# A change to a kernel

A Trainium2 kernel in raw Bass for eight cores. Each change is traced through the code before it is run; then its result is given, and at the end why.

## The inputs

The reference program's inputs, by name, type and shape, before any split over the cores:

~~~text
dense_ctx: float32 [1024, 16]
ids: int32 [1024, 32]
tbl_0: float32 [12500, 64]
tbl_1: float32 [125000, 64]
tbl_2: float32 [1250, 64]
tbl_3: float32 [125000, 64]
tbl_4: float32 [125000, 64]
tbl_5: float32 [1000, 64]
tbl_6: float32 [1250, 64]
tbl_7: float32 [1000, 64]
tbl_8: float32 [1250, 64]
tbl_9: float32 [1250, 64]
tbl_10: float32 [12500, 64]
tbl_11: float32 [1000, 64]
tbl_12: float32 [1000, 64]
tbl_13: float32 [1000, 64]
tbl_14: float32 [12500, 64]
tbl_15: float32 [1250, 64]
tbl_16: float32 [12500, 64]
tbl_17: float32 [1250, 64]
tbl_18: float32 [1250, 64]
tbl_19: float32 [1250, 64]
tbl_20: float32 [1250, 64]
tbl_21: float32 [12500, 64]
tbl_22: float32 [12500, 64]
tbl_23: float32 [1000, 64]
tbl_24: float32 [1000, 64]
tbl_25: float32 [12500, 64]
tbl_26: float32 [1000, 64]
tbl_27: float32 [1000, 64]
tbl_28: float32 [1000, 64]
tbl_29: float32 [1250, 64]
tbl_30: float32 [1250, 64]
tbl_31: float32 [1000, 64]
W_top1: float32 [208, 512]
b_top1: float32 [512]
W_top2: float32 [512, 256]
b_top2: float32 [256]
W_top3: float32 [256, 1]
L0_rec_w0: float32 [128, 1024]
L0_rec_b0: float32 [128]
L0_rec_w1: float32 [128, 2048]
L0_rec_b1: float32 [128]
~~~

## The kernel

This version passes the check below. Parts that the changes do not touch are left out, as marked.

~~~python
from contextlib import ExitStack
import numpy as np
import concourse.bass as bass
from concourse import mybir
F32 = mybir.dt.float32
F32R = mybir.dt.float32r
I32 = mybir.dt.int32
ALU = mybir.AluOpType
ACT = mybir.ActivationFunctionType
AXIS = mybir.AxisListType
CORES = 8
P = 128
FIELDS = 32
DIM = 64
HID = 64
DIRECT = 64
OUT = HID + DIRECT
N = 512
SPT = N // DIM
HALF = FIELDS // 2
GATHERS = FIELDS * SPT // P
X_ROWS = 2 * FIELDS
GROUPS = P // FIELDS
RIGHTS = FIELDS // GROUPS
UNIT = RIGHTS // 2
LEFTS = HID // FIELDS
PLAIN = (0, 0)
SPLIT = ((0, UNIT), (1, 0), (1, UNIT))
NSPLIT = len(SPLIT)
PLAINS = UNIT // 2
MIXED = UNIT - PLAINS
FIRST = 1
OTHERS = slice(0, NSPLIT, 2)
LEFT0_STEP = 4
X_SLOTS = 3
OTHER_SLOTS = 2
STACK_SLOTS = 2
PAIR_TILES = 2
ALONE = 2 * PAIR_TILES
ALONE_EARLY = 2
SETS = ((2, 3, 4), (5, 6, 7))
SET_AT = (2, 8)
PAIR_ROWS = HALF * PAIR_TILES
STACK = 3 * PAIR_ROWS
EARLY_GATHERS = 12
EARLY_WRITES = 8
KIND_ALONE = UNIT
KIND_STACK = UNIT + 1
FIRST_KINDS = UNIT + 1
KINDS = FIRST_KINDS + PAIR_TILES
def build(nc, ids, table, spreads, w0_pairs, w0_stacks, w1_blocks, W_top1, W_top2, columns, dense, out):
    S = dense.shape[1]
    DENSE = dense.shape[0]
    TILES = S // SPT
    H1, H2 = W_top1.shape[1], W_top2.shape[1]
    M1, M2 = H1 // P, H2 // P
    LOW = DIRECT + DENSE
    assert FIELDS * 2 == HID == DIM and HALF * SPT == P and TILES % PAIR_TILES == 0
    assert M1 == 2 * LEFTS and M2 == 2 and LOW <= P and TILES > EARLY_GATHERS > EARLY_WRITES
    x_dram = nc.dram_tensor("x_rows", (TILES, X_ROWS, N), F32, kind="Internal").ap()
    with ExitStack() as ctx:
        def sb(name, shape, dt=F32):
            return ctx.enter_context(nc.sbuf_tensor(name, shape, dt))
        def ps(name, shape):
            return ctx.enter_context(nc.psum_tensor(name, shape, F32))
        def sem(name):
            return ctx.enter_context(nc.semaphore(name))
        id_base = sb("id_base", [P, GATHERS * TILES + GATHERS], I32)
        table_rows = sb("table_rows", [P, GATHERS * TILES], I32)
        rows = sb("rows", [P, TILES, GATHERS, DIM])
        xrot = sb("xrot", [P, X_SLOTS, RIGHTS, N])
        xoth = sb("xoth", [P, OTHER_SLOTS, N])
        x32 = sb("x32", [FIELDS, N])
        turns = sb("turns", [FIELDS, 1 + UNIT, P])
        xlow = sb("xlow", [P, N])
        xhigh = sb("xhigh", [P, N])
        z0 = sb("z0", [P, UNIT, N])
        za = sb("za", [P, 2, N])
        zq = sb("zq", [P, N])
        zqh = sb("zqh", [P, N], F32R)
        zql = sb("zql", [P, N], F32R)
        zps = sb("zps", [P, STACK_SLOTS, N], F32R)
# ... lines 83 to 90 left out
        w0 = sb("w0", [P, KINDS, OUT])
# ... lines 92 to 97 left out
        cols = sb("cols", [P, columns.shape[1]])
# ... lines 99 to 105 left out
        flat_rows = rows[:, :, :, :].rearrange("p t g d -> p (t g d)")
        wA = flat_rows[:, 0:2 * H1].rearrange("p (k n) -> p k n", k=2)
        wB = flat_rows[:, 2 * H1:2 * H1 + M1 * H2].rearrange("p (m n) -> p m n", m=M1)
        bias0 = cols[:, 0:1]
        bias1 = cols[:, 1:2]
        biasA = cols[:, 2:2 + M1]
        biasB = cols[:, 2 + M1:2 + M1 + M2]
        wC = cols[:, 2 + M1 + M2:2 + M1 + 2 * M2]
        y0 = ps("y0", [P, N])
        other = ps("other", [P, N])
        y1 = ps("y1", [P, 2, N])
        topA = ps("topA", [P, LEFTS + MIXED, N])
        left = topA[:, 0:LEFTS, :]
        spread = [y1[:, 0, :], y1[:, 1, :]] + [topA[:, LEFTS + m, :] for m in range(2)]
        zm = topA[:, LEFTS:LEFTS + MIXED, :]
        ids_in = sem("ids_in")
        rows_known = sem("rows_known")
        gathered = [sem(f"gathered{t}") for t in range(TILES)]
        x_written = [sem(f"x_written{t}") for t in range(TILES)]
        w0_in = sem("w0_in")
        cols_in = sem("cols_in")
# ... lines 127 to 134 left out
        w1_high = sem("w1_high")
        w1_low = sem("w1_low")
        spreads_in = sem("spreads_in")
        x32_in = sem("x32_in")
        x_spread = sem("x_spread")
        x_copied = sem("x_copied")
        x_first_in = [sem(f"x_first_in{s}") for s in range(X_SLOTS)]
        x_second_in = [sem(f"x_second_in{s}") for s in range(X_SLOTS)]
        other_in = [sem(f"other_in{s}") for s in range(OTHER_SLOTS)]
        other_ready = sem("other_ready")
        alone_in = [sem(f"alone_in{t}") for t in range(ALONE)]
        alone_made = sem("alone_made")
        alone_late_made = sem("alone_late_made")
# ... lines 148 to 153 left out
        z0_made = sem("z0_made")
# ... lines 155 to 158 left out
        l0_done = sem("l0_done")
# ... lines 160 to 166 left out
        w1m_low = sem("w1m_low")
# ... lines 168 to 180 left out
        X_LOADS = GROUPS * 16
        OTHER_LOADS = GROUPS * 16
        STACK_LOADS = 3 * 16
        LEFT_PARTS = (2, 4)
        LOWER, UPPER = range(GROUPS // 2), range(GROUPS // 2, GROUPS)
        LAST = TILES - 1
        block = ctx.enter_context(nc.Block())
        def at_least(eng, s, value):
            if value > 0:
                eng.wait_ge(s, value)
        def view(ap, offset, dims):
            return bass.AP(ap.tensor, ap.offset + offset, [list(ap.ap[0])] + [list(d) for d in dims])
        def x_rows(t, row, dims):
            return bass.AP(x_dram.tensor, x_dram.offset + (t * X_ROWS + row) * N, [list(d) for d in dims])
        def set_pairs_before(k):
            return sum(len(s) for s in SETS[:k])
        def first_loads(t):
            return (t // X_SLOTS + (1 if t % X_SLOTS else 0)) * X_LOADS
        def second_loads(t):
            return (t // X_SLOTS + 1) * X_LOADS
        def load_x(eng, t, halves, groups=range(GROUPS)):
            s = t % X_SLOTS
            for h in halves:
                for g in groups:
                    src = x_rows(t, RIGHTS * g + UNIT * h, [[N, FIELDS], [1, UNIT * N]])
                    eng.dma_start(
                        xrot[FIELDS * g:FIELDS * (g + 1), s, UNIT * h:UNIT * (h + 1), :].rearrange("p j n -> p (j n)"),
                        src).then_inc((x_second_in if h else x_first_in)[s], 16)
        def load_x32(eng, g):
            mine = slice(HALF * g, HALF * (g + 1))
            eng.dma_start(x32[mine, :].rearrange("f (s d) -> f s d", d=DIM), rows[:, 0, g, :]).then_inc(x32_in, 16)
        def other_loads(t):
            return (t // OTHER_SLOTS + t % OTHER_SLOTS) * OTHER_LOADS
        def load_alone(eng, t):
            g = FIELDS * t
            for part, row in ((xlow, 0), (xhigh, HALF)):
                eng.dma_start(part[g:g + FIELDS, :],
                              x_rows(t, row, [[N, FIELDS], [1, N]])).then_inc(alone_in[t], 16)
        def write_x(eng, t, copy):
            dst = x_rows(t, copy * FIELDS, [[DIM, P], [HALF * N, GATHERS], [1, DIM]])
            eng.dma_start(dst, rows[:, t, :, :]).then_inc(x_written[t], 16)
        def load_other(eng, t, groups=range(GROUPS)):
            for g in groups:
                eng.dma_start(xoth[FIELDS * g:FIELDS * (g + 1), t % OTHER_SLOTS, :],
                              x_rows(t, LEFT0_STEP * g, [[N, FIELDS], [1, N]])).then_inc(other_in[t % OTHER_SLOTS], 16)
        @block.gpsimd
        def _(pool):
            pool.wait_ge(ids_in, 16)
            nc.gpsimd.tensor_tensor(
                table_rows[:].rearrange("p (t g) -> p t g", g=GATHERS),
                id_base[:, 0:GATHERS * TILES].rearrange("p (t g) -> p t g", g=GATHERS),
                view(id_base[:], GATHERS * TILES, [[0, TILES], [1, GATHERS]]),
                ALU.add).then_inc(rows_known, 1)
            pool.wait_ge(rows_known, 1)
            def gather(t, g):
                n = GATHERS * t + g
                pool.indirect_dma_start(
                    out=rows[:, t, g, :], out_offset=None, in_=table,
                    in_offset=bass.IndirectOffsetOnAxis(ap=table_rows[:, n:n + 1], axis=0),
                ).then_inc(gathered[t], 16)
            def low1(i, t):
                pool.wait_ge(z_high[i], t + 1)
                at_least(pool, low_done[i], t)
                nc.gpsimd.tensor_tensor(zl[:, i, :, :], z[:, i, :, :], zh[:, i, :, :].bitcast(F32),
                                        ALU.subtract).then_inc(z_low[i], 1)
            def products_alone_late():
                for t in range(ALONE):
                    pool.wait_ge(alone_in[t], 32)
                nc.gpsimd.tensor_tensor(za[:, 1, :], xlow[:], xhigh[:], ALU.mult).then_inc(alone_late_made, 1)
            def products_set(k):
                pool.wait_ge(set_in, 32 * set_pairs_before(k + 1))
                if k:
                    pool.wait_ge(set_high, k)
                    pool.wait_ge(set_low, k)
                mine = slice(0, PAIR_ROWS * len(SETS[k]))
                nc.gpsimd.tensor_tensor(zq[mine, :], xlow[mine, :], xhigh[mine, :], ALU.mult).then_inc(set_made, 1)
            def low_set(k):
                pool.wait_ge(set_high, k + 1)
                if k:
                    for s in range(STACK_SLOTS):
                        used = [n for n in range(SETS[0][0], SETS[k][0]) if n % STACK_SLOTS == s]
                        pool.wait_ge(stack_in[s], len(used) * STACK_LOADS)
                mine = slice(0, PAIR_ROWS * len(SETS[k]))
                nc.gpsimd.tensor_tensor(zql[mine, :], zq[mine, :], zqh[mine, :].bitcast(F32),
                                        ALU.subtract).then_inc(set_low, 1)
            for t in range(EARLY_GATHERS):
                for g in range(GATHERS):
                    gather(t, g)
            pool.wait_ge(alone_made, ALONE_EARLY)
            low1(FIRST, 0)
            gather(EARLY_GATHERS, 0)
            low1(0, 0)
            gather(EARLY_GATHERS, 1)
            products_alone_late()
            low1(2, 0)
            for t in range(1, TILES):
                if t in SET_AT:
                    products_set(SET_AT.index(t))
                low1(0, t)
                if t + EARLY_GATHERS < TILES:
                    gather(t + EARLY_GATHERS, 0)
                if t in SET_AT:
                    low_set(SET_AT.index(t))
                if t < LAST:
                    low1(1, t)
                if t + EARLY_GATHERS < TILES:
                    gather(t + EARLY_GATHERS, 1)
                if t < LAST:
                    low1(2, t)
        @block.sync
        def _(sp):
            sp.dma_start(id_base[:], ids).then_inc(ids_in, 16)
            def load_set(k):
                for m, n in enumerate(SETS[k]):
                    g = PAIR_ROWS * m
                    both = [[N, HALF], [X_ROWS * N, PAIR_TILES], [1, N]]
                    sp.dma_start(xlow[g:g + PAIR_ROWS, :], x_rows(PAIR_TILES * n, 0, both)).then_inc(set_in, 16)
                    sp.dma_start(xhigh[g:g + PAIR_ROWS, :], x_rows(PAIR_TILES * n, HALF, both)).then_inc(set_in, 16)
            def stack_pair(n):
                k = next(k for k, s in enumerate(SETS) if n in s)
                g = PAIR_ROWS * SETS[k].index(n)
                s = n % STACK_SLOTS
                sp.wait_ge(set_high, k + 1)
                sp.wait_ge(set_low, k + 1)
                if n > SETS[0][0] + 1:
                    sp.wait_ge(l0_done, PAIR_TILES * (n - 1))
                for part, source in enumerate((zqh, zqh, zql)):
                    sp.dma_start(zps[PAIR_ROWS * part:PAIR_ROWS * (part + 1), s, :].bitcast(F32),
                                 source[g:g + PAIR_ROWS, :].bitcast(F32)).then_inc(stack_in[s], 16)
            sp.wait_ge(gathered[0], 16 * GATHERS)
            load_x32(sp, 0)
            for copy in range(2):
                write_x(sp, 0, copy)
            sp.wait_ge(gathered[1], 16 * GATHERS)
            for copy in range(2):
                write_x(sp, 1, copy)
            sp.wait_ge(x_written[0], 32)
            load_alone(sp, 0)
            load_x(sp, 0, [1])
            sp.wait_ge(x_written[1], 32)
            load_other(sp, 1)
            load_alone(sp, 1)
            load_x(sp, 1, [0])
            for t in range(2, 4):
                sp.wait_ge(gathered[t], 16 * GATHERS)
                for copy in range(2):
                    write_x(sp, t, copy)
            load_x(sp, 1, [1])
            sp.wait_ge(x_written[2], 32)
            load_other(sp, 2)
            load_alone(sp, 2)
            sp.wait_ge(x_written[3], 32)
            load_alone(sp, 3)
            load_x(sp, 2, range(2))
            for t in range(4, EARLY_WRITES):
                sp.wait_ge(gathered[t], 16 * GATHERS)
                for copy in range(2):
                    write_x(sp, t, copy)
            for t in range(TILES):
                if t + EARLY_WRITES < TILES:
                    sp.wait_ge(gathered[t + EARLY_WRITES], 16 * GATHERS)
                    for copy in range(2):
                        write_x(sp, t + EARLY_WRITES, copy)
                if t + 1 in SET_AT:
                    k = SET_AT.index(t + 1)
                    for m in SETS[k]:
                        for u in range(PAIR_TILES * m, PAIR_TILES * (m + 1)):
                            sp.wait_ge(x_written[u], 32)
                    if k:
                        sp.wait_ge(set_made, k)
                    else:
                        sp.wait_ge(alone_made, ALONE_EARLY)
                        sp.wait_ge(alone_late_made, 1)
                    load_set(k)
                n = t // PAIR_TILES + 1
                if t % PAIR_TILES == 0 and ALONE <= PAIR_TILES * n < TILES:
                    stack_pair(n)
                if t + X_SLOTS < TILES:
                    u = t + X_SLOTS
                    sp.wait_ge(x_written[u], 32)
                    sp.wait_ge(other_ready, u - OTHER_SLOTS + 1)
                    load_other(sp, u)
                    sp.wait_ge(plain_made, t + 1)
# ... lines 364 to 380 left out
        def _(act):
            def place_other(t):
                act.wait_ge(other_in[t % OTHER_SLOTS], other_loads(t))
                act.wait_ge(z0_made, UNIT * t)
                nc.scalar.activation(other[:], xoth[:, t % OTHER_SLOTS, :], ACT.Copy).then_inc(other_ready, 1)
            def hidden_out(t, i):
                act.wait_ge(l0_done, t + 1)
                if i == 0:
                    at_least(act, plain_made, t)
                    at_least(act, mixed_made, t)
                    at_least(act, z_made[0], t)
                else:
                    at_least(act, z_made[1], t)
                    at_least(act, z_made[2], t)
                pieces = ((0, 0, HID), (HID, 0, HID)) if i == 0 else tuple(
                    (FIELDS * g, FIELDS * (1 - g % 2), FIELDS) for g in range(GROUPS))
                for dst, h, n in pieces:
                    nc.scalar.activation(left[dst:dst + n, i, :], y0[DIRECT + h:DIRECT + h + n, :], ACT.Relu,
                                         bias=bias0[DIRECT + h:DIRECT + h + n, :]).then_inc(left_ready[i], 1)
            def direct_out(t):
                act.wait_ge(l0_done, t + 1)
                nc.scalar.activation(y0[0:DIRECT, :], y0[0:DIRECT, :], ACT.Relu,
                                     bias=bias0[0:DIRECT, :]).then_inc(direct_relu, 1)
            def last_out(t):
                act.wait_ge(low_done[NSPLIT - 1], t + 1)
                nc.scalar.activation(y1[:, t % 2, :], y1[:, t % 2, :], ACT.Relu, bias=bias1).then_inc(last_relu, 1)
            def round1(i, t):
                act.wait_ge(z_made[i], t + 1)
                at_least(act, high_done[i], t)
                at_least(act, z_low[i], t)
                nc.scalar.activation(zh[:, i, :, :], z[:, i, :, :], ACT.Copy).then_inc(z_high[i], 1)
            def round_mixed(t):
                act.wait_ge(mixed_made, t + 1)
                at_least(act, mixed_high_done, t)
                at_least(act, mixed_low, t)
                nc.scalar.activation(zmh[:], zm, ACT.Copy).then_inc(mixed_high, 1)
            def round_set(k):
                act.wait_ge(set_made, k + 1)
                if k:
                    for s in range(STACK_SLOTS):
                        used = [n for n in range(SETS[0][0], SETS[k][0]) if n % STACK_SLOTS == s]
                        act.wait_ge(stack_in[s], len(used) * STACK_LOADS)
                rows_of = slice(0, PAIR_ROWS * len(SETS[k]))
                nc.scalar.activation(zqh[rows_of, :], zq[rows_of, :], ACT.Copy).then_inc(set_high, 1)
            act.dma_start(turns[:], spreads).then_inc(spreads_in, 16)
            act.wait_ge(ids_in, 16)
            nc.scalar.activation(hB[:, 0, 0:1], id_base[:, 0:1].bitcast(F32), ACT.Copy)
            act.dma_start(w0_ab, w0_pairs).then_inc(w0_in, 16)
            act.wait_ge(gathered[0], 16 * GATHERS)
            load_x32(act, 1)
            act.dma_start(w1p[:], w1_blocks[:, 0, :, :]).then_inc(w1p_in, 16)
            act.dma_start(cols[:], columns).then_inc(cols_in, 16)
            act.dma_start(w1s[:, FIRST, :, :], w1_blocks[:, 1 + FIRST, :, :]).then_inc(w1_in[0], 16)
            act.dma_start(w0_st, w0_stacks).then_inc(w0_stack_in, 16)
            act.dma_start(w1s[:, OTHERS, :, :], w1_blocks[:, 1 + OTHERS.start:1 + OTHERS.stop:OTHERS.step, :, :]).then_inc(w1_in[1], 16)
            for j in range(UNIT):
                act.wait_ge(x_spread, j + 1)
                nc.scalar.activation(xrot[:, 0, j, :], spread[j], ACT.Copy).then_inc(x_copied, 1)
            act.wait_ge(w1p_in, 16)
            nc.scalar.activation(w1mh[:], w1p[:, PLAINS:UNIT, :], ACT.Copy).then_inc(w1m_high, 1)
            act.wait_ge(w1_in[0], 16)
            nc.scalar.activation(w1h[:, FIRST, :, :], w1s[:, FIRST, :, :], ACT.Copy).then_inc(w1_high, 1)
            act.wait_ge(stack_folded, 1)
            nc.scalar.activation(wp[0:STACK, :, :], w0[0:STACK, KIND_STACK:KINDS, :], ACT.Copy).then_inc(wp_high, 1)
            act.wait_ge(w1_in[1], 16)
            nc.scalar.activation(w1h[:, OTHERS, :, :], w1s[:, OTHERS, :, :], ACT.Copy).then_inc(w1_high, 1)
            act.wait_ge(cols_in, 16)
            hidden_out(0, 0)
            place_other(1)
            direct_out(0)
            hidden_out(0, 1)
            round_mixed(0)
            round1(FIRST, 0)
            round1(0, 0)
# ... lines 455 to 458 left out
            hidden_out(1, 1)
            for t in range(1, TILES):
                round1(0, t)
                if t in SET_AT:
                    round_set(SET_AT.index(t))
                round1(1, t)
                round_mixed(t)
                if t + 2 < TILES:
                    place_other(t + 2)
                round1(2, t)
                if t + 1 < TILES:
                    direct_out(t + 1)
                    hidden_out(t + 1, 0)
                    hidden_out(t + 1, 1)
# ... lines 473 to 482 left out
            act.wait_ge(y_mm, 1)
            nc.scalar.activation(yrow[0:1, :], y1[0:1, 0, 0:S], ACT.Copy).then_inc(y_ready, 1)
        @block.vector
        def _(dve):
            def low_weights(units, n):
                dve.wait_ge(w1_high, n)
                nc.vector.tensor_tensor(w1l[:, units, :, :], w1s[:, units, :, :], w1h[:, units, :, :].bitcast(F32),
                                        ALU.subtract).then_inc(w1_low, 1)
            def low_stack():
                dve.wait_ge(wp_high, 1)
                mine = slice(PAIR_ROWS, 2 * PAIR_ROWS)
                nc.vector.tensor_tensor(wp[mine, :, :], w0[mine, KIND_STACK:KINDS, :], wp[mine, :, :].bitcast(F32),
                                        ALU.subtract).then_inc(wp_low, 1)
            def products_alone(t):
                dve.wait_ge(alone_in[t], 32)
                mine = slice(FIELDS * t, FIELDS * (t + 1))
                nc.vector.tensor_tensor(za[mine, 0, :], xlow[mine, :], xhigh[mine, :], ALU.mult).then_inc(alone_made, 1)
            def products0_start():
                dve.wait_ge(other_ready, 1)
                for j in range(UNIT):
                    dve.wait_ge(x_copied, j + 1)
                    nc.vector.tensor_tensor(z0[:, j, :], other[:], xrot[:, 0, j, :], ALU.mult).then_inc(z0_made, 1)
            def products0(t):
                s = t % X_SLOTS
                dve.wait_ge(x_first_in[s], first_loads(t))
                dve.wait_ge(other_ready, t + 1)
                dve.wait_ge(l0_done, t)
                nc.vector.tensor_tensor(z0[:], view(other[:], 0, [[0, UNIT], [1, N]]), xrot[:, s, 0:UNIT, :],
                                        ALU.mult).then_inc(z0_made, UNIT)
            def operands(unit, t):
                i, first = unit
                s = t % X_SLOTS
                dve.wait_ge(left_ready[i], (t + 1) * LEFT_PARTS[i])
                if first:
                    dve.wait_ge(x_second_in[s], second_loads(t))
                elif t:
                    dve.wait_ge(x_first_in[s], first_loads(t))
                else:
                    dve.wait_ge(x_copied, UNIT)
                return view(left[:, i, :], 0, [[0, UNIT], [1, N]]), xrot[:, s, first:first + UNIT, :]
            def products_plain(t):
                hidden, x = operands(PLAIN, t)
                at_least(dve, plain_done, t)
                nc.vector.tensor_tensor(zp[:], hidden[:, 0:PLAINS, :], x[:, 0:PLAINS, :], ALU.mult).then_inc(plain_made, 1)
            def products_mixed(t):
                hidden, x = operands(PLAIN, t)
                at_least(dve, mixed_low, t)
                nc.vector.tensor_tensor(zm, hidden[:, PLAINS:UNIT, :], x[:, PLAINS:UNIT, :],
                                        ALU.mult).then_inc(mixed_made, 1)
            def low_mixed(t):
                dve.wait_ge(mixed_high, t + 1)
                at_least(dve, mixed_low_done, t)
                nc.vector.tensor_tensor(zml[:], zm, zmh[:].bitcast(F32), ALU.subtract).then_inc(mixed_low, 1)
            def products1(i, t):
                hidden, x = operands(SPLIT[i], t)
                at_least(dve, z_low[i], t)
                nc.vector.tensor_tensor(z[:, i, :, :], hidden, x, ALU.mult).then_inc(z_made[i], 1)
            def low1(i, t):
                dve.wait_ge(z_high[i], t + 1)
                at_least(dve, low_done[i], t)
                nc.vector.tensor_tensor(zl[:, i, :, :], z[:, i, :, :], zh[:, i, :, :].bitcast(F32),
                                        ALU.subtract).then_inc(z_low[i], 1)
            def sum_direct(t):
                dve.wait_ge(direct_relu, t + 1)
                nc.vector.reduce_sum(sum_low[0:DIRECT, t * SPT:(t + 1) * SPT],
                                     y0[0:DIRECT, :].rearrange("p (a d) -> p a d", d=DIM),
                                     axis=AXIS.X).then_inc(direct_summed, 1)
            def sum_last(t):
                dve.wait_ge(last_relu, t + 1)
                nc.vector.reduce_sum(sum_high[:, t * SPT:(t + 1) * SPT],
                                     y1[:, t % 2, :].rearrange("p (a d) -> p a d", d=DIM),
                                     axis=AXIS.X).then_inc(last_summed, 1)
            dve.wait_ge(w0_in, 16)
            nc.vector.tensor_tensor(w0[:, 0:FIRST_KINDS, :], w0_ab[:, 0, :, :], w0_ab[:, 1, :, :], ALU.add).then_inc(w0_folded, 1)
            dve.wait_ge(w0_folded, 1)
            nc.vector.tensor_copy(w0[0:FIELDS, 0, :], w0_ab[0:FIELDS, 0, 0, :]).then_inc(w0_folded, 1)
            products0_start()
            products_alone(0)
            dve.wait_ge(w1m_high, 1)
            nc.vector.tensor_tensor(w1ml[:], w1p[:, PLAINS:UNIT, :], w1mh[:].bitcast(F32), ALU.subtract).then_inc(w1m_low, 1)
            low_weights(FIRST, 1)
            dve.wait_ge(w0_stack_in, 16)
            nc.vector.tensor_tensor(w0[:, KIND_STACK:KINDS, :], w0_st[:, 0, :, :], w0_st[:, 1, :, :],
                                    ALU.add).then_inc(stack_folded, 1)
            low_stack()
            low_weights(OTHERS, 2)
            products_plain(0)
            products0(1)
            products_alone(1)
            sum_direct(0)
            products_mixed(0)
            products1(FIRST, 0)
            low_mixed(0)
            products1(0, 0)
            dve.wait_ge(w1_low, 2)
            products1(2, 0)
            for t in range(1, TILES):
# ... lines 580 to 594 left out
            for m in range(1, M1, 2):
                dve.wait_ge(hA_mm, m + 1)
                nc.vector.tensor_scalar(hA[:, m, :], topA[:, m, 0:S], biasA[:, m:m + 1], 0.0, op0=ALU.add,
                                        op1=ALU.max).then_inc(hA_ready[1], 1)
        @block.tensor
        def _(pe):
            def layer0(t):
                if t:
                    for i in range(LEFTS):
                        pe.wait_ge(left_ready[i], t * LEFT_PARTS[i])
                    pe.wait_ge(direct_summed, t)
                for j in range(UNIT):
                    pe.wait_ge(z0_made, UNIT * t + j + 1)
                    nc.tensor.matmul(y0[:], w0[:, j, :], z0[:, j, :], start=(j == 0), stop=False)
                if t < ALONE:
                    late = t >= ALONE_EARLY
                    if late:
                        pe.wait_ge(alone_late_made, 1)
                    else:
                        pe.wait_ge(alone_made, t + 1)
                    mine = slice(FIELDS * t, FIELDS * t + HALF)
                    mm = nc.tensor.matmul(y0[:], w0[mine, KIND_ALONE, :], za[mine, 1 if late else 0, :],
                                          start=False, stop=True)
                else:
                    n = t // PAIR_TILES
                    s = n % STACK_SLOTS
                    pe.wait_ge(stack_in[s], len([m for m in range(SETS[0][0], n + 1) if m % STACK_SLOTS == s]) * STACK_LOADS)
                    mm = nc.tensor.matmul(y0[:], wp[0:STACK, t % PAIR_TILES, :], zps[0:STACK, s, :], start=False, stop=True)
                mm.then_inc(l0_done, 1)
            def layer1_plain(t):
                at_least(pe, last_summed, t - 1)
                pe.wait_ge(plain_made, t + 1)
                for j in range(PLAINS):
                    mm = nc.tensor.matmul(y1[:, t % 2, :], w1p[:, j, :], zp[:, j, :], start=(j == 0), stop=False)
                mm.then_inc(plain_done, 1)
            def mixed_highs(t):
                pe.wait_ge(mixed_high, t + 1)
                for j in range(MIXED):
                    for w in (w1mh, w1ml):
                        mm = nc.tensor.matmul(y1[:, t % 2, :], w[:, j, :], zmh[:, j, :], start=False, stop=False)
                mm.then_inc(mixed_high_done, 1)
            def mixed_lows(t):
                pe.wait_ge(mixed_low, t + 1)
                for j in range(MIXED):
                    mm = nc.tensor.matmul(y1[:, t % 2, :], w1mh[:, j, :], zml[:, j, :], start=False, stop=False)
                mm.then_inc(mixed_low_done, 1)
            def layer1_high(i, t):
                pe.wait_ge(z_high[i], t + 1)
                for j in range(UNIT):
                    for w in (w1h, w1l):
                        mm = nc.tensor.matmul(y1[:, t % 2, :], w[:, i, j, :], zh[:, i, j, :], start=False, stop=False)
                mm.then_inc(high_done[i], 1)
            def layer1_low(i, t):
                pe.wait_ge(z_low[i], t + 1)
                for j in range(UNIT):
                    mm = nc.tensor.matmul(y1[:, t % 2, :], w1h[:, i, j, :], zl[:, i, j, :], start=False,
                                          stop=(i == NSPLIT - 1 and j == UNIT - 1))
                mm.then_inc(low_done[i], 1)
            def spread_x():
                nc.tensor.matmul(other[:], turns[:, 0, :], x32[:],
                                 start=True, stop=True).then_inc(other_ready, 1)
                for j in range(UNIT):
                    nc.tensor.matmul(spread[j], turns[:, 1 + j, :], x32[:],
                                     start=True, stop=True).then_inc(x_spread, 1)
            pe.wait_ge(spreads_in, 16)
            pe.wait_ge(x32_in, GATHERS * 16)
            spread_x()
            pe.wait_ge(w0_folded, 2)
            layer0(0)
            pe.wait_ge(w1p_in, 16)
            layer1_plain(0)
            layer0(1)
            pe.wait_ge(w1_low, 1)
            layer1_high(FIRST, 0)
            pe.wait_ge(w1m_low, 1)
            mixed_highs(0)
            mixed_lows(0)
            layer1_low(FIRST, 0)
            pe.wait_ge(w1_low, 2)
            layer1_high(0, 0)
            layer1_high(2, 0)
            layer1_low(0, 0)
            for t in range(1, TILES):
                if t + 1 == ALONE:
                    pe.wait_ge(wp_low, 1)
                if t + 1 < TILES:
                    layer0(t + 1)
# ... lines 682 to 717 left out
def pair_fields():
    g, q = (a.reshape(P, 1) for a in np.unravel_index(np.arange(P), (GROUPS, FIELDS)))
    j = np.arange(UNIT).reshape(1, UNIT)
    left = np.broadcast_to((LEFT0_STEP * g + q) % FIELDS, (P, UNIT))
    right = (RIGHTS * g + j + q) % FIELDS
    r, tile = (a.reshape(P, 1) for a in np.unravel_index(np.arange(P) % PAIR_ROWS, (HALF, PAIR_TILES)))
    mine = (tile == np.arange(PAIR_TILES).reshape(1, PAIR_TILES)) & (np.arange(P).reshape(P, 1) < STACK)
    alone = q < HALF
    left = np.concatenate([left, np.where(alone, q, FIELDS), np.where(mine, r, FIELDS)], axis=1)
    right = np.concatenate([right, np.where(alone, q + HALF, FIELDS), np.where(mine, r + HALF, FIELDS)], axis=1)
    return left, right
def kernel(**inputs):
# ... lines 730 to 733 left out
    B = ids.shape[0]
    S = B // CORES
    TILES = S // SPT
# ... lines 737 to 740 left out
    def direct_first(w):
        return np.concatenate([w[HID:], w[:HID]], axis=0)
    w0 = direct_first(a["L0_rec_w0"]).reshape(OUT, FIELDS, FIELDS)
    w0 = np.pad(w0, ((0, 0), (0, 1), (0, 1))).transpose(1, 2, 0)
# ... lines 745 to 751 left out
    units = [w1[FIELDS * ((g + i) % LEFTS) + q, (RIGHTS * g + first + j + q) % FIELDS] for i, first in (PLAIN,) + SPLIT]
    w1_blocks = np.ascontiguousarray(np.stack(units, axis=1))
    m = np.arange(P)
    turned = [(LEFT0_STEP * (m // FIELDS) + m) % FIELDS] + [(RIGHTS * (m // FIELDS) + k + m) % FIELDS for k in range(UNIT)]
    spreads = np.stack([np.arange(FIELDS).reshape(FIELDS, 1) == f for f in turned], axis=1).astype(np.float32)
    W1 = a["W_top1"]
    W_top1 = np.concatenate([W1[:DIRECT], W1[DIRECT + OUT:], W1[DIRECT:DIRECT + OUT]], axis=0)
    W_top2 = np.ascontiguousarray(a["W_top2"])
    columns = np.concatenate([direct_first(a["L0_rec_b0"]).reshape(P, 1), a["L0_rec_b1"].reshape(P, 1),
                              a["b_top1"].reshape(-1, P).T, a["b_top2"].reshape(-1, P).T,
                              a["W_top3"].reshape(-1, P).T], axis=1)
    columns = np.ascontiguousarray(columns)
    maps = []
    for core in range(CORES):
        mine = slice(core * S, (core + 1) * S)
# ... lines 767 to 772 left out
    aps = {name: nc.dram_tensor(name, v.shape, mybir.dt.from_np(v.dtype), kind="ExternalInput").ap()
           for name, v in maps[0].items()}
    out = nc.dram_tensor("out_y", (S, 1), F32, kind="ExternalOutput").ap()
# ... lines 776 to 780 left out
~~~

## The check

Each version is built for the chip and then run in the instruction-level simulator with its race detector on. The run must end, and the outputs must be finite and agree with the reference within bounds. A version can fail by a data race, a semaphore race, a deadlock, NaN or inf, wrong values, a read of memory that it has not written, or a refusal by the build. The simulator fills memory that was never written with NaN and refuses most reads of bytes that still belong to an earlier tile.

## Change 1, to the kernel above

~~~diff
--- before.py
+++ after.py
@@ -36,14 +36,15 @@
 OTHER_SLOTS = 2
 STACK_SLOTS = 2
 PAIR_TILES = 2
+SPREAD = 2
 ALONE = 2 * PAIR_TILES
-ALONE_EARLY = 2
 SETS = ((2, 3, 4), (5, 6, 7))
-SET_AT = (2, 8)
+SET_AT = (1, 8)
 PAIR_ROWS = HALF * PAIR_TILES
 STACK = 3 * PAIR_ROWS
-EARLY_GATHERS = 12
-EARLY_WRITES = 8
+EARLY_GATHERS = 13
+EARLY_WRITES = 10
+WARM = 7
 KIND_ALONE = UNIT
 KIND_STACK = UNIT + 1
 FIRST_KINDS = UNIT + 1
@@ -70,12 +71,13 @@
         rows = sb("rows", [P, TILES, GATHERS, DIM])
         xrot = sb("xrot", [P, X_SLOTS, RIGHTS, N])
         xoth = sb("xoth", [P, OTHER_SLOTS, N])
-        x32 = sb("x32", [FIELDS, N])
-        turns = sb("turns", [FIELDS, 1 + UNIT, P])
+        turns = sb("turns", [P, UNIT + 2, P])
+        xt = sb("xt", [FIELDS, SPREAD, N])
         xlow = sb("xlow", [P, N])
         xhigh = sb("xhigh", [P, N])
         z0 = sb("z0", [P, UNIT, N])
-        za = sb("za", [P, 2, N])
+        za = sb("za", [PAIR_TILES * FIELDS, N])
+        za_early = sb("za_early", [FIELDS, SPREAD, N])
         zq = sb("zq", [P, N])
         zqh = sb("zqh", [P, N], F32R)
         zql = sb("zql", [P, N], F32R)
@@ -106,6 +108,7 @@
         flat_rows = rows[:, :, :, :].rearrange("p t g d -> p (t g d)")
         wA = flat_rows[:, 0:2 * H1].rearrange("p (k n) -> p k n", k=2)
         wB = flat_rows[:, 2 * H1:2 * H1 + M1 * H2].rearrange("p (m n) -> p m n", m=M1)
+        x32 = zps[:, 0:SPREAD, :].bitcast(F32)
         bias0 = cols[:, 0:1]
         bias1 = cols[:, 1:2]
         biasA = cols[:, 2:2 + M1]
@@ -116,7 +119,9 @@
         y1 = ps("y1", [P, 2, N])
         topA = ps("topA", [P, LEFTS + MIXED, N])
         left = topA[:, 0:LEFTS, :]
-        spread = [y1[:, 0, :], y1[:, 1, :]] + [topA[:, LEFTS + m, :] for m in range(2)]
+        spread = [[y1[:, 0, :], y1[:, 1, :], topA[:, LEFTS, :], topA[:, LEFTS + 1, :]],
+                  [y1[:, 1, :], topA[:, 1, :], y1[:, 1, :], topA[:, 1, :]]]
+        turned = [y1[0:FIELDS, 0, :], y1[0:FIELDS, 1, :]]
         zm = topA[:, LEFTS:LEFTS + MIXED, :]
         ids_in = sem("ids_in")
         rows_known = sem("rows_known")
@@ -135,7 +140,10 @@
         w1_high = sem("w1_high")
         w1_low = sem("w1_low")
         spreads_in = sem("spreads_in")
-        x32_in = sem("x32_in")
+        x32_in = [sem(f"x32_in{t}") for t in range(SPREAD)]
+        zeros_made = sem("zeros_made")
+        t_spread = sem("t_spread")
+        t_copied = sem("t_copied")
         x_spread = sem("x_spread")
         x_copied = sem("x_copied")
         x_first_in = [sem(f"x_first_in{s}") for s in range(X_SLOTS)]
@@ -195,7 +203,7 @@
         def set_pairs_before(k):
             return sum(len(s) for s in SETS[:k])
         def first_loads(t):
-            return (t // X_SLOTS + (1 if t % X_SLOTS else 0)) * X_LOADS
+            return (t // X_SLOTS + (1 if t % X_SLOTS >= SPREAD else 0)) * X_LOADS
         def second_loads(t):
             return (t // X_SLOTS + 1) * X_LOADS
         def load_x(eng, t, halves, groups=range(GROUPS)):
@@ -206,13 +214,13 @@
                     eng.dma_start(
                         xrot[FIELDS * g:FIELDS * (g + 1), s, UNIT * h:UNIT * (h + 1), :].rearrange("p j n -> p (j n)"),
                         src).then_inc((x_second_in if h else x_first_in)[s], 16)
-        def load_x32(eng, g):
+        def load_x32(eng, t, g):
             mine = slice(HALF * g, HALF * (g + 1))
-            eng.dma_start(x32[mine, :].rearrange("f (s d) -> f s d", d=DIM), rows[:, 0, g, :]).then_inc(x32_in, 16)
+            eng.dma_start(x32[mine, t, :].rearrange("f (s d) -> f s d", d=DIM), rows[:, t, g, :]).then_inc(x32_in[t], 16)
         def other_loads(t):
-            return (t // OTHER_SLOTS + t % OTHER_SLOTS) * OTHER_LOADS
+            return t // OTHER_SLOTS * OTHER_LOADS
         def load_alone(eng, t):
-            g = FIELDS * t
+            g = FIELDS * (t - SPREAD)
             for part, row in ((xlow, 0), (xhigh, HALF)):
                 eng.dma_start(part[g:g + FIELDS, :],
                               x_rows(t, row, [[N, FIELDS], [1, N]])).then_inc(alone_in[t], 16)
@@ -244,9 +252,10 @@
                 nc.gpsimd.tensor_tensor(zl[:, i, :, :], z[:, i, :, :], zh[:, i, :, :].bitcast(F32),
                                         ALU.subtract).then_inc(z_low[i], 1)
             def products_alone_late():
-                for t in range(ALONE):
+                for t in range(SPREAD, ALONE):
                     pool.wait_ge(alone_in[t], 32)
-                nc.gpsimd.tensor_tensor(za[:, 1, :], xlow[:], xhigh[:], ALU.mult).then_inc(alone_late_made, 1)
+                mine = slice(0, PAIR_TILES * FIELDS)
+                nc.gpsimd.tensor_tensor(za[:], xlow[mine, :], xhigh[mine, :], ALU.mult).then_inc(alone_late_made, 1)
             def products_set(k):
                 pool.wait_ge(set_in, 32 * set_pairs_before(k + 1))
                 if k:
@@ -266,25 +275,24 @@
             for t in range(EARLY_GATHERS):
                 for g in range(GATHERS):
                     gather(t, g)
-            pool.wait_ge(alone_made, ALONE_EARLY)
+            def gather_late(t):
+                n = GATHERS * EARLY_GATHERS + t
+                if n < GATHERS * TILES:
+                    gather(n // GATHERS, n % GATHERS)
             low1(FIRST, 0)
-            gather(EARLY_GATHERS, 0)
+            gather_late(0)
             low1(0, 0)
-            gather(EARLY_GATHERS, 1)
             products_alone_late()
             low1(2, 0)
             for t in range(1, TILES):
+                low1(0, t)
                 if t in SET_AT:
                     products_set(SET_AT.index(t))
-                low1(0, t)
-                if t + EARLY_GATHERS < TILES:
-                    gather(t + EARLY_GATHERS, 0)
+                gather_late(t)
+                if t < LAST:
+                    low1(1, t)
                 if t in SET_AT:
                     low_set(SET_AT.index(t))
-                if t < LAST:
-                    low1(1, t)
-                if t + EARLY_GATHERS < TILES:
-                    gather(t + EARLY_GATHERS, 1)
                 if t < LAST:
                     low1(2, t)
         @block.sync
@@ -308,23 +316,22 @@
                     sp.dma_start(zps[PAIR_ROWS * part:PAIR_ROWS * (part + 1), s, :].bitcast(F32),
                                  source[g:g + PAIR_ROWS, :].bitcast(F32)).then_inc(stack_in[s], 16)
             sp.wait_ge(gathered[0], 16 * GATHERS)
-            load_x32(sp, 0)
+            sp.wait_ge(zeros_made, 2)
+            load_x32(sp, 0, 0)
             for copy in range(2):
                 write_x(sp, 0, copy)
             sp.wait_ge(gathered[1], 16 * GATHERS)
+            for g in range(GATHERS):
+                load_x32(sp, 1, g)
             for copy in range(2):
                 write_x(sp, 1, copy)
             sp.wait_ge(x_written[0], 32)
-            load_alone(sp, 0)
             load_x(sp, 0, [1])
-            sp.wait_ge(x_written[1], 32)
-            load_other(sp, 1)
-            load_alone(sp, 1)
-            load_x(sp, 1, [0])
             for t in range(2, 4):
                 sp.wait_ge(gathered[t], 16 * GATHERS)
                 for copy in range(2):
                     write_x(sp, t, copy)
+            sp.wait_ge(x_written[1], 32)
             load_x(sp, 1, [1])
             sp.wait_ge(x_written[2], 32)
             load_other(sp, 2)
@@ -349,7 +356,6 @@
                     if k:
                         sp.wait_ge(set_made, k)
                     else:
-                        sp.wait_ge(alone_made, ALONE_EARLY)
                         sp.wait_ge(alone_late_made, 1)
                     load_set(k)
                 n = t // PAIR_TILES + 1
@@ -422,20 +428,28 @@
                         act.wait_ge(stack_in[s], len(used) * STACK_LOADS)
                 rows_of = slice(0, PAIR_ROWS * len(SETS[k]))
                 nc.scalar.activation(zqh[rows_of, :], zq[rows_of, :], ACT.Copy).then_inc(set_high, 1)
-            act.dma_start(turns[:], spreads).then_inc(spreads_in, 16)
+            def copy_spread(t, j):
+                act.wait_ge(x_spread, UNIT * t + j + 1)
+                nc.scalar.activation(xrot[:, t, j, :], spread[t][j], ACT.Copy).then_inc(x_copied, 1)
+            def copy_turned(t):
+                act.wait_ge(t_spread, t + 1)
+                nc.scalar.activation(xt[:, t, :], turned[t], ACT.Copy).then_inc(t_copied, 1)
+            act.dma_start(cols[:], columns).then_inc(cols_in, 16)
+            act.wait_ge(zeros_made, 1)
+            act.dma_start(turns[0:FIELDS, :, :], spreads).then_inc(spreads_in, 16)
             act.wait_ge(ids_in, 16)
             nc.scalar.activation(hB[:, 0, 0:1], id_base[:, 0:1].bitcast(F32), ACT.Copy)
             act.dma_start(w0_ab, w0_pairs).then_inc(w0_in, 16)
             act.wait_ge(gathered[0], 16 * GATHERS)
-            load_x32(act, 1)
+            act.wait_ge(zeros_made, 2)
+            load_x32(act, 0, 1)
             act.dma_start(w1p[:], w1_blocks[:, 0, :, :]).then_inc(w1p_in, 16)
-            act.dma_start(cols[:], columns).then_inc(cols_in, 16)
             act.dma_start(w1s[:, FIRST, :, :], w1_blocks[:, 1 + FIRST, :, :]).then_inc(w1_in[0], 16)
             act.dma_start(w0_st, w0_stacks).then_inc(w0_stack_in, 16)
             act.dma_start(w1s[:, OTHERS, :, :], w1_blocks[:, 1 + OTHERS.start:1 + OTHERS.stop:OTHERS.step, :, :]).then_inc(w1_in[1], 16)
             for j in range(UNIT):
-                act.wait_ge(x_spread, j + 1)
-                nc.scalar.activation(xrot[:, 0, j, :], spread[j], ACT.Copy).then_inc(x_copied, 1)
+                copy_spread(0, j)
+            copy_turned(0)
             act.wait_ge(w1p_in, 16)
             nc.scalar.activation(w1mh[:], w1p[:, PLAINS:UNIT, :], ACT.Copy).then_inc(w1m_high, 1)
             act.wait_ge(w1_in[0], 16)
@@ -446,8 +460,13 @@
             nc.scalar.activation(w1h[:, OTHERS, :, :], w1s[:, OTHERS, :, :], ACT.Copy).then_inc(w1_high, 1)
             act.wait_ge(cols_in, 16)
             hidden_out(0, 0)
-            place_other(1)
+            copy_spread(1, 0)
+            copy_spread(1, 1)
             direct_out(0)
+            copy_spread(1, 2)
+            copy_spread(1, 3)
+            copy_turned(1)
+            act.wait_ge(x_copied, UNIT * SPREAD)
             hidden_out(0, 1)
             round_mixed(0)
             round1(FIRST, 0)
@@ -459,13 +478,13 @@
             hidden_out(1, 1)
             for t in range(1, TILES):
                 round1(0, t)
-                if t in SET_AT:
-                    round_set(SET_AT.index(t))
                 round1(1, t)
                 round_mixed(t)
                 if t + 2 < TILES:
                     place_other(t + 2)
                 round1(2, t)
+                if t in SET_AT:
+                    round_set(SET_AT.index(t))
                 if t + 1 < TILES:
                     direct_out(t + 1)
                     hidden_out(t + 1, 0)
@@ -494,14 +513,14 @@
                 nc.vector.tensor_tensor(wp[mine, :, :], w0[mine, KIND_STACK:KINDS, :], wp[mine, :, :].bitcast(F32),
                                         ALU.subtract).then_inc(wp_low, 1)
             def products_alone(t):
-                dve.wait_ge(alone_in[t], 32)
-                mine = slice(FIELDS * t, FIELDS * (t + 1))
-                nc.vector.tensor_tensor(za[mine, 0, :], xlow[mine, :], xhigh[mine, :], ALU.mult).then_inc(alone_made, 1)
-            def products0_start():
-                dve.wait_ge(other_ready, 1)
+                dve.wait_ge(t_copied, t + 1)
+                nc.vector.tensor_tensor(za_early[:, t, :], other[0:FIELDS, :], xt[:, t, :], ALU.mult).then_inc(alone_made, 1)
+            def products0_start(t):
+                dve.wait_ge(other_ready, t + 1)
+                at_least(dve, l0_done, t)
                 for j in range(UNIT):
-                    dve.wait_ge(x_copied, j + 1)
-                    nc.vector.tensor_tensor(z0[:, j, :], other[:], xrot[:, 0, j, :], ALU.mult).then_inc(z0_made, 1)
+                    dve.wait_ge(x_copied, UNIT * t + j + 1)
+                    nc.vector.tensor_tensor(z0[:, j, :], other[:], xrot[:, t, j, :], ALU.mult).then_inc(z0_made, 1)
             def products0(t):
                 s = t % X_SLOTS
                 dve.wait_ge(x_first_in[s], first_loads(t))
@@ -515,10 +534,10 @@
                 dve.wait_ge(left_ready[i], (t + 1) * LEFT_PARTS[i])
                 if first:
                     dve.wait_ge(x_second_in[s], second_loads(t))
-                elif t:
+                elif t < SPREAD:
+                    dve.wait_ge(x_copied, UNIT * (t + 1))
+                else:
                     dve.wait_ge(x_first_in[s], first_loads(t))
-                else:
-                    dve.wait_ge(x_copied, UNIT)
                 return view(left[:, i, :], 0, [[0, UNIT], [1, N]]), xrot[:, s, first:first + UNIT, :]
             def products_plain(t):
                 hidden, x = operands(PLAIN, t)
@@ -552,11 +571,14 @@
                 nc.vector.reduce_sum(sum_high[:, t * SPT:(t + 1) * SPT],
                                      y1[:, t % 2, :].rearrange("p (a d) -> p a d", d=DIM),
                                      axis=AXIS.X).then_inc(last_summed, 1)
+            nc.vector.memset(turns[:], 0.0).then_inc(zeros_made, 1)
+            nc.vector.memset(x32, 0.0).then_inc(zeros_made, 1)
+            nc.vector.memset(zq[:], 0.0).then_inc(zeros_made, 1)
             dve.wait_ge(w0_in, 16)
             nc.vector.tensor_tensor(w0[:, 0:FIRST_KINDS, :], w0_ab[:, 0, :, :], w0_ab[:, 1, :, :], ALU.add).then_inc(w0_folded, 1)
             dve.wait_ge(w0_folded, 1)
             nc.vector.tensor_copy(w0[0:FIELDS, 0, :], w0_ab[0:FIELDS, 0, 0, :]).then_inc(w0_folded, 1)
-            products0_start()
+            products0_start(0)
             products_alone(0)
             dve.wait_ge(w1m_high, 1)
             nc.vector.tensor_tensor(w1ml[:], w1p[:, PLAINS:UNIT, :], w1mh[:].bitcast(F32), ALU.subtract).then_inc(w1m_low, 1)
@@ -567,10 +589,10 @@
             low_stack()
             low_weights(OTHERS, 2)
             products_plain(0)
-            products0(1)
+            products_mixed(0)
+            products0_start(1)
             products_alone(1)
             sum_direct(0)
-            products_mixed(0)
             products1(FIRST, 0)
             low_mixed(0)
             products1(0, 0)
@@ -606,15 +628,13 @@
                 for j in range(UNIT):
                     pe.wait_ge(z0_made, UNIT * t + j + 1)
                     nc.tensor.matmul(y0[:], w0[:, j, :], z0[:, j, :], start=(j == 0), stop=False)
-                if t < ALONE:
-                    late = t >= ALONE_EARLY
-                    if late:
-                        pe.wait_ge(alone_late_made, 1)
-                    else:
-                        pe.wait_ge(alone_made, t + 1)
-                    mine = slice(FIELDS * t, FIELDS * t + HALF)
-                    mm = nc.tensor.matmul(y0[:], w0[mine, KIND_ALONE, :], za[mine, 1 if late else 0, :],
-                                          start=False, stop=True)
+                if t < SPREAD:
+                    pe.wait_ge(alone_made, t + 1)
+                    mm = nc.tensor.matmul(y0[:], w0[0:HALF, KIND_ALONE, :], za_early[0:HALF, t, :], start=False, stop=True)
+                elif t < ALONE:
+                    pe.wait_ge(alone_late_made, 1)
+                    mine = slice(FIELDS * (t - SPREAD), FIELDS * (t - SPREAD) + HALF)
+                    mm = nc.tensor.matmul(y0[:], w0[mine, KIND_ALONE, :], za[mine, :], start=False, stop=True)
                 else:
                     n = t // PAIR_TILES
                     s = n % STACK_SLOTS
@@ -650,28 +670,38 @@
                     mm = nc.tensor.matmul(y1[:, t % 2, :], w1h[:, i, j, :], zl[:, i, j, :], start=False,
                                           stop=(i == NSPLIT - 1 and j == UNIT - 1))
                 mm.then_inc(low_done[i], 1)
-            def spread_x():
-                nc.tensor.matmul(other[:], turns[:, 0, :], x32[:],
-                                 start=True, stop=True).then_inc(other_ready, 1)
+            def spread_x(t):
+                pe.wait_ge(x32_in[t], GATHERS * 16)
+                if t:
+                    pe.wait_ge(z0_made, UNIT * t)
+                    pe.wait_ge(alone_made, t)
+                nc.tensor.matmul(other[:], turns[:, 0, :], x32[:, t, :], start=True, stop=True).then_inc(other_ready, 1)
                 for j in range(UNIT):
-                    nc.tensor.matmul(spread[j], turns[:, 1 + j, :], x32[:],
-                                     start=True, stop=True).then_inc(x_spread, 1)
+                    if t:
+                        pe.wait_ge(x_copied, (2, 4, 5, 6)[j])
+                    nc.tensor.matmul(spread[t][j], turns[:, 1 + j, :], x32[:, t, :], start=True, stop=True).then_inc(x_spread, 1)
+                pe.wait_ge(x_copied, (1, 7)[t])
+                nc.tensor.matmul(turned[t], turns[:, 1 + UNIT, 0:FIELDS], x32[:, t, :], start=True, stop=True).then_inc(t_spread, 1)
+            pe.wait_ge(zeros_made, 3)
+            pe.wait_ge(ids_in, 16)
+            for _ in range(WARM):
+                nc.tensor.matmul(y1[:, 1, :], zq[:, 0:OUT], zq[:], start=True, stop=True)
             pe.wait_ge(spreads_in, 16)
-            pe.wait_ge(x32_in, GATHERS * 16)
-            spread_x()
+            spread_x(0)
             pe.wait_ge(w0_folded, 2)
             layer0(0)
+            spread_x(1)
             pe.wait_ge(w1p_in, 16)
             layer1_plain(0)
             layer0(1)
+            pe.wait_ge(w1m_low, 1)
+            mixed_highs(0)
             pe.wait_ge(w1_low, 1)
             layer1_high(FIRST, 0)
-            pe.wait_ge(w1m_low, 1)
-            mixed_highs(0)
             mixed_lows(0)
-            layer1_low(FIRST, 0)
             pe.wait_ge(w1_low, 2)
             layer1_high(0, 0)
+            layer1_low(FIRST, 0)
             layer1_high(2, 0)
             layer1_low(0, 0)
             for t in range(1, TILES):
@@ -752,7 +782,7 @@
     units = [w1[FIELDS * ((g + i) % LEFTS) + q, (RIGHTS * g + first + j + q) % FIELDS] for i, first in (PLAIN,) + SPLIT]
     w1_blocks = np.ascontiguousarray(np.stack(units, axis=1))
     m = np.arange(P)
-    turned = [(LEFT0_STEP * (m // FIELDS) + m) % FIELDS] + [(RIGHTS * (m // FIELDS) + k + m) % FIELDS for k in range(UNIT)]
+    turned = [(LEFT0_STEP * (m // FIELDS) + m) % FIELDS] + [(RIGHTS * (m // FIELDS) + k + m) % FIELDS for k in range(UNIT)] + [(HALF + m) % FIELDS]
     spreads = np.stack([np.arange(FIELDS).reshape(FIELDS, 1) == f for f in turned], axis=1).astype(np.float32)
     W1 = a["W_top1"]
     W_top1 = np.concatenate([W1[:DIRECT], W1[DIRECT + OUT:], W1[DIRECT:DIRECT + OUT]], axis=0)
~~~

### Trace

1. The hunks in order.
- Constants: `SPREAD = 2`, `SET_AT = (1, 8)`, 13 early gathers, 10 early writes, `WARM = 7`.
- Buffers: `turns` [128,6,128], new `xt` and `za_early`, `za` cut to 64 rows, `x32` a view of `zps`.
- PSUM: `spread[1]` uses y1 bank 1 and `topA[:, 1]`; `turned` uses rows 0:32 of each y1 bank.
- Semaphores: `x32_in` per tile, `zeros_made`, `t_spread`, `t_copied`.
- Count helpers `first_loads`, `other_loads`, and `load_alone`.
- Pool: late product on 64 rows, `gather_late`, sets reordered.
- SP: early loads of tile 1 dropped, `load_x32` for tile 1 added.
- ACT: `copy_spread`, `copy_turned`, `place_other(1)` gone, `round_set` later.
- DVE: three memsets, `products0_start(1)`, new `products_alone`, mixed earlier.
- PE: warm matmuls, `spread_x(1)`, turned matmul, layer-1 order. Host: a sixth spread.

2. Zero fill. DVE clears `turns`, `x32`, `zq`, giving `zeros_made` 1, 2, 3. ACT waits 1 before its DMA into `turns[0:FIELDS]`; SP and ACT wait 2 before `load_x32`; PE waits 3. The K=128 matmuls therefore read data in rows 0-31 and zeros in 32-127 for both operands. The host list has 1+4+1 = 6 entries, matching `UNIT + 2`. Nothing unwritten is read.

3. Warm matmuls read `zq[:, 0:OUT]` (128 columns) and `zq[:]` (512), and write y1 bank 1. The later spread[0][1] starts on the same queue; the Trainium skill's TensorE page says matmuls complete in program order. Does Pool overwrite `zq` too soon? `products_set(0)` follows Pool's `low1(FIRST, 0)`, which waits on `z_high[1]`, then ACT, then DVE's products on `left_ready`, then `l0_done`, issued after the warm matmuls. Ordered.

4. Banks in spread_x(0): `other`, y1 banks 0 and 1, topA 2 and 3. The turned matmul reuses bank 0 after `x_copied` 1. Then spread_x(1): `other` needs `z0_made` 4 and `alone_made` 1, so both readers of tile 0 are finished. The waits (2,4,5,6) fit: bank 1 after copy 2, topA 1 unused before, bank 1 after copy 5 (its tile-1 j=0 copy), topA 1 after copy 6. Turned waits 7, the j=2 copy. No PE write meets an ACT read on a bank.

5. Next users of those banks. `layer1_plain(0)` starts bank 0; PE already passed `alone_made` 1, which follows `t_copied` 1. `layer1_plain(1)` takes bank 1; layer0(1) waited for `alone_made` 2, after `t_copied` 2. ACT writes topA 1 in `hidden_out(0, 1)` only after `x_copied` 8. DVE writes zm in topA 2,3 after `operands` waits `x_copied` 4. The four claims close by these waits.

6. Does `place_other(2)` overwrite `other` while `products_alone(1)` reads it? On DVE's side it waits only `z0_made` 8, made before that product. But ACT first passes `round1(FIRST, 0)`, waiting on `z_made[1]`, issued by DVE after `products_alone(1)`. The PSUM page calls the VectorE queue strict FIFO, and the Vector page says the next op does not start until the pipe empties unless not held; between them DVE also runs `sum_direct(0)`. Its exact place is in left-out ACT lines 455 to 458, all after that round. The printed order closes it.

7. Start-up cycle? ACT: hidden_out(0,0) needs l0_done 1; copy (1,0) needs x_spread 5, where PE needs x32_in[1] = 32 (two SP loads after gathered[1]) and x_copied 2. Copies (1,1), (1,2), (1,3) need 6, 7, 8, and PE needs 4, 5, 6: each already supplied. DVE runs plain and mixed on `left_ready[0]` 2, then products0_start(1), with `l0_done` 1. `products_alone(1)` gets t_copied 2; `sum_direct(0)` gets direct_relu, issued earlier on ACT. PE's layer0(1) needs left_ready[1] 4 and direct_summed 1, both now reachable. Then mixed_high, z_high[1], mixed_low, z_high[0] come in the order ACT and DVE make them. No cycle.

8. Values. `other[0:32]` holds field m, `xt` field (16+m)%32; the first 16 products match `w0[0:HALF, KIND_ALONE]`. Tiles 2 and 3 use xlow rows 0:32 and 32:64, and `mine` is 0:16 and 32:48, as in both `za` and `w0`. The DVE product has one PSUM and one SBUF input, which is legal.

9. Counts, loads of 64. first_loads: t=2 gives 64, t=3 64, t=4 64, t=5 128; tiles 0 and 1 have no first-half loads, so slots 0 and 1 first fill at tiles 3 and 4. other_loads: t=2 and t=3 both 64, t=15 gives 448 = tiles 3..15 in slot 1. second_loads keeps its loads. `other_ready` is 2 from PE, then ACT at 3; place_other(2) follows z0_made 8, so increments are ordered.

10. `x32` shares `zps`. Could `stack_pair(2)` overwrite it early? It waits `set_high` 1, made by ACT after `copy_turned(1)`, which waited t_spread 2, the last x32 read. All 96 rows used by a stack matmul are written by its three DMAs. Whether the builder objects to an F32 memset into an F32R tensor is not settled by the printed lines; the existing DMAs write it through the same bitcast.

11. Sets at t=1. SP at t=0 waits x_written for tiles 4..9, all issued (10 early writes), and `alone_late_made`, which needs only early loads. Dropping `alone_made` is sound: early products no longer read xlow. Pool: low1(0,1), products_set(0) on set_in 96, low1(1,1), then low_set(0) on set_high 1. ACT makes that after round1(2,1), which needs no later Pool work. SP stacks at t=2. Set 1: tiles 10..15 are written by SP t=5; load at t=7 and stack at t=8 follow other tile 10's load at t=7, so ACT reaches round_set(1).

12. Gathers: 26 early, then gather_late(0..5) covers n = 26..31, tiles 13 to 15. SP writes tile 13 at t=3, 15 at t=5, after Pool trips 1 and 5, whose x was loaded earlier. No stall.

13. Space grows by about 4.5 KiB per partition (turns +512, xt +4096, za_early +4096, x32 and za −2048 each); the total cannot be formed. The uses of `rows` for top weights lie in left-out lines.

14. No fault follows from the printed lines. The riskiest access is the reuse of `other` and `zps`, closed by the waits on `alone_made`, `z_made[1]` and `set_high`. Remaining doubt is a build refusal over space or the F32R view. A pass is forecast.

Verdict before the run: it passes the check (chance of passing: 82 in 100).

### Result

The version passed the check. It also gave the right result on a Trainium2 chip.

## Why change 1 passed

A near version failed with a data race:

~~~text
RaceCondition: Single-core race (core 0)
WRITE(topA) without proper synchronization with prior op READ(topA) which is Activation instruction #25, but this WRITE is only synchronized with Activation instructions through #24.
Prior Instruction I-760 : ACT Activation wait:S[x_spread]>=8 out=[dt.float32@xrot_set+5632:[[12288, 128], [1, 512]]] in=[dt.float32@topA_set+512:[[2048, 128], [1, 512]], 0, 1, 0] func=ActivationFunctionType.Copy  update:S[x_copied]++1
[cut]
~~~

From that version to this one:

~~~diff
--- before.py
+++ after.py
@@ -467,4 +467,5 @@
             copy_spread(1, 3)
             copy_turned(1)
+            act.wait_ge(x_copied, UNIT * SPREAD)
             hidden_out(0, 1)
             round_mixed(0)
~~~

The easiest place to break is `topA[:, 1]`. The new `spread[1]` puts tile 1's second and fourth spreads in that bank, which is also `left[:, 1, :]`. `copy_spread(1, 3)` reads it on ACT, and `hidden_out(0, 1)` soon writes it on ACT.

`act.wait_ge(x_copied, UNIT * SPREAD)` asks for 8, the count that `copy_spread(1, 3)`'s own increment reaches, so the read has completed before the write.

The near version lacks only that line. Its message names the read as Activation instruction #25: input at `topA_set+512`, wait `x_spread` >= 8, which is that copy. It says that the WRITE of `topA` is ordered only through #24. The writer is not identified in the cut text; `hidden_out(0, 1)` is the likely one. Its `l0_done` wait is satisfied by tile 0. The chain behind `copy_turned(1)` runs through PE's `x_copied` wait for 7, likely the source of #24.

The deciding rule is the message's: ACT's own queue order does not protect a read from a later ACT write. The Trainium skill's PSUM page calls the ScalarE queue strict FIFO. The earlier kernel's `spread` list held only y1 and topA banks 2 and 3, so this pair did not exist. This version also ran correctly on the chip; the near version there: not run.

The trace in hindsight. Step 5 decided it: "ACT writes topA 1 in `hidden_out(0, 1)` only after `x_copied` 8". The last step nevertheless named `other` and `zps` as riskiest.

Step 11 is false in "needs only early loads": on Pool, `products_alone_late()` stands behind `low1(FIRST, 0)` and `low1(0, 0)`, which wait for `z_high` of units 1 and 0. Those need tile 0's work and, by the order on ACT and DVE, tile 1's spread; none of it waits for SP's loop, so no cycle follows. Step 11 is also false in that set 1's load at t=7 follows tile 10's `load_other`: in that trip SP issues `load_set(1)` before `load_other(sp, 10)`. Only the stack at t=8 follows it, which is what lets ACT reach `round_set(1)`.

Step 1 is false in "early loads of tile 1 dropped": `load_x(sp, 1, [1])` stays, and `load_alone(sp, 0)` goes too.

Step 6 rested partly on left-out ACT lines. The result settles the doubts of steps 10, 13 and 14: the build took the F32R view and the space.

To carry over. When a change makes an engine read PSUM bytes that the same engine later rewrites, check for a wait or an explicit drain that covers that last read; a wait reaching only the read before it was reported as a race here.
